# A change to a kernel

A Trainium2 kernel in raw Bass. Each change is traced through the code before it is run; then its result is given, and at the end why.

## The inputs

From the reference program:

~~~python
kernel_name = 'mk_gnn_ffn_d2_gnn_r8_8fb75c'
~~~

The reference program's inputs, by name, type and shape:

~~~text
x: float32 [1250, 512]
src: int32 [20000]
dst: int32 [20000]
edge_weight: float32 [20000]
L0_gnn_eps: float32 []
L0_gnn_W1: float32 [512, 1024]
L0_gnn_b1: float32 [1024]
L0_gnn_g1: float32 [1024]
L0_gnn_be1: float32 [1024]
L0_gnn_W2: float32 [1024, 512]
L0_gnn_b2: float32 [512]
L0_gnn_g2: float32 [512]
L0_gnn_be2: float32 [512]
L0_ffn_gate_w: float32 [1, 512, 8]
L0_ffn_experts: float32 [8, 512, 512]
L1_gnn_weight: float32 [512, 512]
L1_ffn_rw: float32 [7, 512]
L1_ffn_rb: float32 [7]
L1_ffn_w1: float32 [8, 512, 2048]
L1_ffn_b1: float32 [8, 2048]
L1_ffn_w2: float32 [8, 2048, 512]
L1_ffn_b2: float32 [8, 512]
~~~

## The kernel

This version passes the check below. Parts that the changes do not touch are left out, as marked.

~~~python
from contextlib import ExitStack
import numpy as np
import concourse.bass as bass
from concourse import mybir
F32 = mybir.dt.float32
F32R = mybir.dt.float32r
F16 = mybir.dt.float16
BF16 = mybir.dt.bfloat16
I32 = mybir.dt.int32
ACT = mybir.ActivationFunctionType
ALU = mybir.AluOpType
X = mybir.AxisListType.X
N = 1250
D = 512
TR = 125
NT = N // TR
EVEN_ROWS = 112
KD = D // 128
# ... lines 19 to 23 left out
SET = 3
# ... lines 25 to 39 left out
PLACES = 160
NP = NE * PLACES
CH = PLACES // 2
NG = NP // 128
# ... lines 44 to 66 left out
def shape_constants():
# ... lines 68 to 94 left out
    for r, s in enumerate(SHIFTS):
# ... lines 96 to 132 left out
    def wait(self, n=None):
        self.engine.wait_ge(self.semaphore, self.n if n is None else n)
    def then(self, ins):
        n = self.mark(ins)
        self.wait()
        return n
# ... lines 139 to 143 left out
def phase_adjacency(nc, sem, g):
    RING = 3
# ... lines 146 to 165 left out
    E = room("column_onehot", [EB, RING, SET_PAIRS, COLUMNS], F32)
    L = room("low_onehot", [EB, RING, SET_PAIRS, 128], F32)
    LW = room("low_weighted", [EB, RING, SET_PAIRS, 128], F32)
# ... lines 169 to 194 left out
    var = sem("a_var")
    dev = sem("a_dev")
# ... lines 197 to 223 left out
    def bank(n, which):
        return g.psum[:, 2 * (n % RING) + which, 0:SET * COLUMNS]
    def piece(n, which, j):
        return g.psum[:, 2 * (n % RING) + which, j * COLUMNS:(j + 1) * COLUMNS]
# ... lines 228 to 235 left out
    with nc.Block() as block:
        @block.sync
        def _(sp):
# ... lines 239 to 246 left out
            for i in range(0, NT, 2):
                sp.dma_start(g.x_rows[0:EVEN_ROWS, i:i + 2, :], x_tiles[0:EVEN_ROWS, i:i + 2, :]).then_inc(g.x_loaded, 16)
            sp.dma_start(g.x_rows[EVEN_ROWS:TR, :, :], x_tiles[EVEN_ROWS:TR, :, :]).then_inc(g.x_loaded, 16)
        @block.vector
        def _(v):
# ... lines 252 to 256 left out
            s.then(v.tensor_scalar(win_i[:, :], raw_i[:, 1, :], float(WIN_MUL), 0.0, ALU.mult, ALU.add))
# ... lines 258 to 262 left out
            for a in range(4):
                at.spread = s.mark(v.tensor_scalar(spread[:, a, :], g.ones[0:EQ, 0:NW], extent[:, a:a + 1], None,
                                                   ALU.mult))
            v.wait_ge(src_loaded, 16)
            s.then(v.tensor_scalar(scaled_i[:, :], raw_i[:, 0, :], float(SRC_MUL), float(16 << SRC_SHIFT),
                                   ALU.mult, ALU.add))
            s.then(v.tensor_single_scalar(high_i[:, :], scaled_i[:, :], SRC_SHIFT, ALU.logical_shift_right))
            s.mark(v.scalar_tensor_tensor(out=keylow[:, 1, :], in0=high_i[:, :], scalar=-float(TR),
                                          in1=raw_i[:, 0, :], op0=ALU.mult, op1=ALU.add))
            s.then(v.scalar_tensor_tensor(out=part_key[:, :], in0=win_i[:, :], scalar=float(KEY - WIN),
                                          in1=raw_i[:, 1, :], op0=ALU.mult, op1=ALU.add))
            at.keyed = s.mark(v.scalar_tensor_tensor(out=keylow[:, 0, :], in0=high_i[:, :], scalar=float(WIN),
                                                     in1=part_key[:, :], op0=ALU.mult, op1=ALU.add))
# ... lines 276 to 279 left out
            s.then(v.scalar_tensor_tensor(out=meets[:, :], in0=ext[:, 1], scalar=g.rowno[0:NW, :],
                                          in1=meets1[:, :], op0=ALU.is_ge, op1=ALU.mult))
            s.mark(v.scalar_tensor_tensor(out=pick[:, 0, :], in0=meets[:, :], scalar=-256.0,
                                          in1=g.blkno[0:NW, :], op0=ALU.mult, op1=ALU.add))
            s.then(v.tensor_tensor(pick[:, 1, :], meets[:, :], g.blkno[0:NW, :], ALU.mult))
# ... lines 285 to 288 left out
            at.diag = s.mark(v.tensor_scalar(diag[:, :], g.ident[0:NW, 0:NW], lohi[:, 0:1], None, ALU.mult))
# ... lines 290 to 303 left out
            first = [v.alloc_register(f"v_first{j}") for j in range(SET)]
# ... lines 305 to 311 left out
            for n in range(NSETS):
                pairs = pairs_of(n)
                windows = slice(n * SET, n * SET + pairs // SLOTS)
                if n == 0:
                    v.wait_ge(pair_copied, LOW_COPIED)
                if n >= RING:
                    v.wait_ge(used, n - RING + 1)
                shape = [EB, pairs, 128]
                v.tensor_tensor(L[:, n % RING, 0:pairs], g.lows[0:EB, :].unsqueeze(1).to_broadcast(shape),
# ... lines 321 to 330 left out
                v.tensor_tensor(E[:, n % RING, 0:pairs], g.columns[0:EB, :].unsqueeze(1).to_broadcast(shape),
# ... lines 332 to 334 left out
                with v.Fori(0, extra[n % LOAD]) as k:
                    lo = load_first(v, first, n)
# ... lines 337 to 351 left out
                if n in TILE_SET:
# ... lines 353 to 355 left out
                    v.bn_stats(g.stats[:, i, :], g.x_rows[:, i, :]).then_inc(stat, 1)
                if n == DEV_SET - 1:
                    s.mark(v.tensor_scalar(g.eps0[:, :], g.eps0[:, :], 1.0, None, ALU.add))
                    v.wait_ge(stat, NT)
                    for t in range(NT):
                        v.bn_aggr(g.meanvar[:, t, :], g.stats[:, t, :]).then_inc(var, 1)
            v.wait_ge(dev, 1)
            s.then(v.reciprocal(g.rstd[:, :], g.dev[:, :]))
            s.then(v.scalar_tensor_tensor(out=g.shift[:, :], in0=g.meanvar[:, :, 0], scalar=-1.0, in1=g.rstd[:, :],
                                          op0=ALU.mult, op1=ALU.mult))
# ... lines 366 to 368 left out
        def _(t):
            t.sem_inc(more_used, 2)
            t.sem_inc(drained, 2 * RING)
# ... lines 372 to 378 left out
            rows = [keylow[:, 0, :], keylow[:, 1, :], wraw[:, :]]
            for a, of in enumerate(rows):
# ... lines 381 to 392 left out
            for to, of in ((PICK_LOW, rows[1]), (PICK_KEY, rows[0]), (PICK_WEIGHT, rows[2])):
# ... lines 394 to 401 left out
            for n in range(NSETS):
# ... lines 403 to 409 left out
                if n in TILE_SET:
# ... lines 411 to 419 left out
                    for k in range(KD):
                        ins = t.transpose(g.psum[:, 6, k * TR:(k + 1) * TR], g.x_rows[:, i, k * 128:(k + 1) * 128],
# ... lines 422 to 433 left out
                for q in range(pairs):
                    t.matmul(piece(n, 0, q // SLOTS), ones_of(L[:, n % RING, q, :]), ones_of(E[:, n % RING, q, :]),
                             start=q == 0, stop=False, skip_group_check=True)
                by_scalar = (SET_PAIRS - HERE) * n
                for q in range(pairs):
# ... lines 439 to 442 left out
                    ins = t.matmul(piece(n, 1, q // SLOTS), LW[:, n % RING, q, :], E[:, n % RING, q, :],
# ... lines 444 to 460 left out
        def _(q):
            q.wait_ge(pair_copied, WEIGHT_COPIED)
            for n in range(NSETS):
                pairs = pairs_of(n)
                q.wait_ge(low_made, n + 1)
                if n >= RING:
                    q.wait_ge(used, n - RING + 1)
                for p in range(pairs - HERE, pairs):
                    w, u = n * SET + p // SLOTS, p % SLOTS
                    q.tensor_scalar(LW[:, n % RING, p, :], L[:, n % RING, p, :], g.pair_w[:, w, u:u + 1], None,
                                    ALU.mult).then_inc(weighted_here, 1)
        @block.scalar
        def _(a):
            def drain(n):
                a.wait_ge(summed, n + 1)
                windows = pairs_of(n) // SLOTS
                columns = slice(n * SET * WIN, (n * SET + windows) * WIN)
# ... lines 478 to 490 left out
            first = [a.alloc_register(f"a_first{j}") for j in range(SET)]
            m = a.alloc_register("more_weighted_blocks")
            a.reg_mov(m, 1)
            for n in range(NSETS):
# ... lines 495 to 498 left out
                if n >= RING:
                    a.wait_ge(used, n - RING + 1)
                for q in range(pairs - HERE):
                    w, u = n * SET + q // SLOTS, q % SLOTS
                    a.activation(LW[:, n % RING, q, :], L[:, n % RING, q, :], ACT.Copy,
                                 scale=g.pair_w[:, w, u:u + 1]).then_inc(weighted, 1)
                with a.Fori(0, extra[n % LOAD]) as k:
                    lo = load_first(a, first, n)
                    a.wait_ge(more_made, a.snap(m))
                    for j in range(pairs // SLOTS):
                        b = lo[j] + k
                        ins = a.activation(LW_more[:, n % 2, j, :], L_more[:, n % 2, j, :], ACT.Copy,
                                           scale=g.by_block[:, 2, bass.ds(b + SLOTS, 1)])
                    ins.then_inc(more_weighted, 1)
                    a.reg_add(m, m, 1)
                if n in TILE_SET:
                    i = TILE_SET[n]
                    a.wait_ge(x_turned, i + 1)
                    a.wait_ge(x_gated, i)
                    a.activation(xT[:, :, :], g.psum[:, 6, 0:KD * TR].rearrange("p (k c) -> p k c", k=KD),
                                 ACT.Copy).then_inc(x_copied, 1)
                if n == DEV_SET:
                    a.wait_ge(var, NT)
                    a.activation(g.dev[:, :], g.meanvar[:, :, 1], ACT.Sqrt, bias=g.eps_col[0:TR, :]).then_inc(dev, 1)
                if n >= 1:
                    drain(n - 1)
            drain(NSETS - 1)
class NormSteps:
    LAG = 2
# ... lines 528 to 547 stand in the diff
        self.base = -NT
    def next_rows(self):
        self.base += NT
        return self
    def after(self, t):
        return self.base + t + 1
def deviation(a, g, sems, t):
    a.wait_ge(sems.var, sems.after(t))
    a.activation(g.dev[:, t:t + 1], g.meanvar[:, t, 1:2], ACT.Sqrt, bias=g.eps_col[0:TR, :]).then_inc(sems.dev, 1)
def norm_rows(a, g, to, t):
    return a.activation(to[:, t, :], g.x_rows[:, t, :], ACT.Identity, bias=g.shift[:, t:t + 1],
                        scale=g.rstd[:, t:t + 1])
def cut_products(t, out, stat, mov, start, stop, again=False):
    t.matmul(out, stat[0], mov[0], start=start, stop=False, skip_group_check=again)
    t.matmul(out, stat[0], mov[1], start=False, stop=False, skip_group_check=again)
    return t.matmul(out, stat[1], mov[0], start=False, stop=stop, skip_group_check=again)
def bn_scale_shift(v, s, g, var, dev, n, mean, var_ap, bias, gamma, beta, scale, shift, scratch):
    v.tensor_scalar(scratch[0], var_ap, EPS, None, ALU.add).then_inc(var, 1)
    s.then(v.tensor_tensor(scratch[1], mean, bias, ALU.add))
    s.then(v.tensor_tensor(scratch[1], bias, scratch[1], ALU.subtract))
    v.wait_ge(dev, n)
    s.then(v.reciprocal(scratch[3], scratch[2]))
    s.then(v.tensor_tensor(scale, scratch[3], gamma, ALU.mult))
    s.then(v.tensor_tensor(scratch[1], scratch[1], scale, ALU.mult))
def phase_gnn0(nc, sem, g):
# ... lines 573 to 576 left out
    R = g.rows_cut
# ... lines 578 to 591 left out
    r_hi = sem("g0_rhi")
    r_lo = sem("g0_rlo")
    residual = sem("g0_residual")
    scaled = sem("g0_scaled")
    normed = sem("g0_normed")
# ... lines 597 to 618 left out
    def r_at(k, part):
        return R[:, NT - 1 - k, part, :]
# ... lines 621 to 626 left out
    def W2_cut(k, part):
        return W2_first[:, k, part, :] if k < 2 else W2_rest[:, k - 2, part, :]
    with nc.Block() as block:
# ... lines 630 to 643 left out
        def _(q):
            for t in range(NT):
                q.wait_ge(normed, t + 1)
                q.tensor_tensor(g.x_rows[:, t, :], g.x_rows[:, t, :], g.xn[:, t, :], ALU.add).then_inc(residual, 1)
# ... lines 648 to 651 left out
            q.tensor_tensor(g.gate_part[:, :, :], by_tile, g.rstd[:, :].unsqueeze(2).to_broadcast(shape),
                            ALU.mult).then_inc(gate_step, 1)
            q.tensor_tensor(g.gate_base[:, :, :], g.shift[:, :].unsqueeze(2).to_broadcast(shape),
                            gate_sum.unsqueeze(1).to_broadcast(shape), ALU.mult).then_inc(gate_step, 1)
# ... lines 656 to 661 left out
        def _(a):
# ... lines 663 to 668 left out
            def drain1(m):
# ... lines 670 to 672 left out
                for b, (lo, hi) in enumerate(BLOCKS):
                    a.activation(g.h1[:, m, lo:hi], g.psum[:, bank1(m, b), 0:hi - lo], ACT.Relu,
                                 bias=bn.shift[:, m:m + 1], scale=bn.scale[:, m:m + 1]).then_inc(m1_drained, 1)
# ... lines 676 to 688 left out
            for i, (b, k) in enumerate(order0):
# ... lines 690 to 692 left out
                if b == 0:
                    norm_rows(a, g, g.xn, k).then_inc(normed, 1)
                    a.wait_ge(normed, k + 1)
                    a.activation(r_at(k, 0), g.xn[:, k, :], ACT.Identity).then_inc(r_hi, 1)
# ... lines 697 to 714 left out
        def _(t):
            for i, (b, k) in enumerate(order0):
# ... lines 717 to 719 left out
                if b == 0:
                    t.wait_ge(r_lo, k + 1)
                t.wait_ge(cut, i + 1)
                for d in range(KD):
                    ps = g.psum[:, bank0(b, d), 0:hi - lo]
                    f = slice(d * 128, (d + 1) * 128)
# ... lines 726 to 737 left out
            for m in range(KH0):
# ... lines 739 to 743 left out
                for b, (lo, hi) in enumerate(BLOCKS):
                    if m == 0 and b == 2:
                        t.wait_ge(lo_cut, 3 * KD)
                    for k in range(KD):
                        ins = cut_products(t, g.psum[:, bank1(m, b), 0:hi - lo],
# ... lines 749 to 751 left out
            for i, (b, k) in enumerate(order2):
# ... lines 753 to 761 left out
                for d in range(KD):
                    f = slice(d * 128, (d + 1) * 128)
                    ins = cut_products(t, g.psum[:, bank2(b, d), 0:hi - lo], (W2_cut(k, 0)[:, f], W2_cut(k, 1)[:, f]),
# ... lines 765 to 771 left out
        def _(v):
# ... lines 773 to 790 left out
            def norm1(m):
                v.wait_ge(m1_summed, m + 1)
                for b, (lo, hi) in enumerate(BLOCKS):
                    s.mark(v.bn_stats(bn.stats[:, b, :], g.psum[:, bank1(m, b), 0:hi - lo]))
                s.wait()
                s.then(v.bn_aggr(bn.mv[:, :], bn.stats[:, 0:3, :]))
                c = slice(m, m + 1)
# ... lines 798 to 800 left out
                v.tensor_tensor(bn.shift[:, c], bn.b[:, c], g.be1v[:, c], ALU.add).then_inc(m1_scaled, 1)
# ... lines 802 to 814 left out
            for t in range(NT):
                v.wait_ge(r_hi, t + 1)
                v.tensor_tensor(r_at(t, 1), g.xn[:, t, :], r_at(t, 0).bitcast(F32), ALU.subtract).then_inc(r_lo, 1)
            for t in range(NT):
                v.wait_ge(r_lo, t + 1)
                v.wait_ge(residual, t + 1)
                v.tensor_scalar(g.xn[:, t, :], g.xn[:, t, :], g.eps0[0:TR, :], None, ALU.mult).then_inc(scaled, 1)
# ... lines 822 to 838 left out
            for b, (lo, hi) in enumerate(BLOCKS):
                for d in range(KD):
                    v.wait_ge(m2_drained, KD * b + d + 1)
                    s.mark(v.bn_stats(bn.stats[:, d * 3 + b, :], g.yT[:, d, lo:hi]))
            s.wait()
            for d in range(KD):
                s.mark(v.bn_aggr(bn.mv4[:, d, :], bn.stats[:, 3 * d:3 * d + 3, :]))
# ... lines 846 to 849 left out
            v.tensor_tensor(bn.shift[:, 0:KD], bn.b[:, 0:KD], g.be2v[:, :], ALU.add).then_inc(m2_scaled, 1)
# ... lines 851 to 856 left out
def project(g):
    def produce(t, i, out):
        c = slice(i * TR, (i + 1) * TR)
        for k in range(KD):
            ins = cut_products(t, out, (g.gthi[:, k, c], g.gtlo[:, k, c]),
# ... lines 862 to 880 left out
        ins = t.transpose(g.psum[0:TR, turn_bank(i) + 1, j * TR:(j + 1) * TR],
                          g.A1T[0:TR, r, (c0 + j) * TR:(c0 + j + 1) * TR], g.ident[0:TR, 0:TR])
# ... lines 883 to 892 left out
def phase_route(nc, sem, g, produce, rows):
# ... lines 894 to 933 left out
    added = sem("c_added")
    stats = g.norm.next_rows()
    normed = sem("c_normed")
# ... lines 937 to 959 left out
    with nc.Block() as block:
        @block.vector
        def _(v):
            s = g.steps.on(v)
            lo, hi = BLOCKS[0]
            for d in range(KD // 2, KD):
                at.scaled = s.mark(v.tensor_scalar(g.yT[:, d, lo:hi], g.yT[:, d, lo:hi], g.bn.scale[:, d:d + 1],
                                                   g.bn.shift[:, d:d + 1], ALU.mult, ALU.add))
# ... lines 968 to 971 left out
            norm = NormSteps(v, s, g, stats)
            for i in range(NT + NormSteps.LAG):
                if i < NT:
                    v.wait_ge(produced, i + 1)
                    v.tensor_tensor(g.x_rows[:, i, :], g.x_rows[:, i, :], g.psum[0:TR, i % 4, :],
                                    ALU.add).then_inc(added, 1)
                    v.wait_ge(added, i + 1)
# ... lines 979 to 983 left out
                norm.step(i)
            def cut_rest(e, i):
                half = slice(i % 2 * 256, (i % 2 + 1) * 256)
# ... lines 987 to 990 left out
            v.wait_ge(stats.ready, stats.after(NT - 1))
            s.wait()
            s.mark(v.tensor_tensor(gates[:, :, :], gates[:, :, :], g.rstd[:, :].unsqueeze(2).to_broadcast(shape),
                                   ALU.mult))
            s.then(v.tensor_tensor(gate_shift[:, :, :], g.shift[:, :].unsqueeze(2).to_broadcast(shape),
                                   g.x_gates[:, NT * NE:(NT + 1) * NE].unsqueeze(1).to_broadcast(shape), ALU.mult))
            s.then(v.tensor_tensor(gates[:, :, :], gates[:, :, :], gate_shift[:, :, :], ALU.add))
            s.then(v.tensor_scalar(plan[:, :, :], gates[:, :, :], FLOOR, None, ALU.max))
            for i in range(SINKHORN):
# ... lines 1000 to 1002 left out
                s.then(v.reciprocal(rcol[:, :], g.psum[0:TR, 6, 0:NE]))
                s.then(v.tensor_tensor(plan[:, :, :], plan[:, :, :], rcol[:, :].unsqueeze(1).to_broadcast([TR, NT, NE]),
                                       ALU.mult))
                s.then(v.tensor_reduce(rowsum[:, :], plan[:, :, :], X, ALU.add))
                s.then(v.reciprocal(rrow[:, :], rowsum[:, :]))
                s.then(v.tensor_tensor(plan[:, :, :], plan[:, :, :], rrow[:, :].unsqueeze(2).to_broadcast([TR, NT, NE]),
                                       ALU.mult))
# ... lines 1010 to 1012 left out
            for r, shift in enumerate(SHIFTS):
# ... lines 1014 to 1024 left out
                v.tensor_scalar(enough[:, :], count[:, :], g.digits[:, DG_TOP + r:DG_TOP + r + 1], float(2**shift),
                                ALU.is_ge, ALU.mult).then_inc(to_count, 1)
# ... lines 1027 to 1030 left out
            at.threshold = s.mark(v.tensor_scalar(diag[:, :], g.first16[:, :], bits[:, :].bitcast(F32), None, ALU.mult))
# ... lines 1032 to 1038 left out
            def running():
                s.then(v.tensor_tensor_scan(flat(rank[:, :, :]), g.not_first_tile[0:TR, :],
                                            g.psum[0:TR, 6, 0:NE * NT], 0.0, ALU.mult, ALU.add))
# ... lines 1042 to 1044 left out
            s.then(v.tensor_scalar(need[:, :], need[:, :], -1.0, float(TOP), ALU.mult, ALU.add))
            s.then(v.tensor_tensor(rank[:, :, :], rank[:, :, :], need[:, :].unsqueeze(2).to_broadcast([TR, NE, NT]),
                                   ALU.is_le))
            s.then(v.tensor_tensor(rank[:, :, :], rank[:, :, :], equal[:, :, :], ALU.mult))
            s.then(v.tensor_tensor(chosen[:, :, :], above[:, :, :], rank[:, :, :], ALU.add))
            at.active = s.mark(v.scalar_tensor_tensor(out=active[:, :, :], in0=by_expert, scalar=0.5,
                                                      in1=chosen[:, :, :], op0=ALU.is_gt, op1=ALU.mult))
            s.then(v.tensor_reduce(is_out[:, :], chosen[:, :, :].rearrange("p e t -> p t e"), X, ALU.add))
            s.then(v.tensor_scalar(is_out[:, :], is_out[:, :], 1.0, None, ALU.add))
            s.then(v.reciprocal(is_out[:, :], is_out[:, :]))
# ... lines 1055 to 1058 left out
            s.then(v.tensor_tensor(rank[:, :, :], rank[:, :, :], active[:, :, :], ALU.mult))
# ... lines 1060 to 1070 left out
            s.mark(v.tensor_tensor(token_part[:, :, :, :], hot_group[:, :, :].unsqueeze(3).to_broadcast([TR, NT, NG, 2]),
                                   numbers.unsqueeze(2).to_broadcast([TR, NT, NG, 2]), ALU.mult))
# ... lines 1073 to 1075 left out
            s.mark(v.scalar_tensor_tensor(out=g.share[:, :], in0=place[:, :], scalar=1.0, in1=is_out[:, :],
                                          op0=ALU.min, op1=ALU.mult))
# ... lines 1078 to 1082 left out
        def _(t):
# ... lines 1084 to 1096 left out
            for i in range(NT):
# ... lines 1098 to 1102 left out
                if i >= 4:
                    t.wait_ge(added, i - 3)
# ... lines 1105 to 1111 left out
            t.wait_ge(added, NT)
# ... lines 1113 to 1157 left out
        def _(a):
            def apply(b, d):
                lo, hi = BLOCKS[b]
                a.activation(g.yT[:, d, lo:hi], g.yT[:, d, lo:hi], ACT.Relu, bias=g.bn.shift[:, d:d + 1],
# ... lines 1162 to 1169 left out
            for i in range(NT + 2):
                j = i - 2
                if i < NT:
                    deviation(a, g, stats, i)
# ... lines 1174 to 1176 left out
                if 0 <= j < NT:
                    a.wait_ge(stats.ready, stats.after(j))
                    norm_rows(a, g, rows, j).then_inc(normed, 1)
# ... lines 1180 to 1185 left out
                turn_scalar(a, g, turned_a, moved_a, i)
                if i < 2 * KD:
                    cut_w(i // KD, i % KD)
        @block.gpsimd
        def _(q):
            q.wait_ge(tables_in, 16)
            q.tensor_copy(tables16[:, :], tables[:, 0:C_TOKEN - C_Q]).then_inc(tables_cut, 1)
        @block.sync
        def _(sp):
            for e in range(2):
                sp.dma_start(g.eraw[:, e], g.experts[e].rearrange("(k p) d -> p k d", p=128)).then_inc(
                    g.w_loaded[e], 16)
            sp.dma_start(tables[:, :], g.consts_d[:, C_Q:C_END]).then_inc(tables_in, 16)
            for t in range(NT):
                sp.wait_ge(normed, t + 1)
                sp.dma_start(g.c_d[t * TR:(t + 1) * TR, :], g.c_rows[:, t, :]).then_inc(g.c_stored, 16)
            for e in range(2):
                sp.wait_ge(w_lo, len(SHIFTS) * (e + 1))
                sp.dma_start(g.eraw[:, e], g.experts[e + 2].rearrange("(k p) d -> p k d", p=128)).then_inc(
# ... lines 1205 to 1210 stand in the diff
        self.lo_cut = sem("g1_lo")
        self.used = sem("g1_used")
# ... lines 1213 to 1219 stand in the diff
        if i >= self.RING:
            a.wait_ge(self.used, i - self.RING + 1)
        a.activation(g.a1hi[:, i % self.RING, 0:hi - lo], g.A1T[0:TR, k, lo:hi], ACT.Copy).then_inc(self.hi_cut, 1)
    def scalar_drain(self, a, b):
        g, (lo, hi) = self.g, BLOCKS[b]
        a.wait_ge(self.summed, b + 1)
# ... lines 1226 to 1234 stand in the diff
        g, (b, k) = self.g, self.order[i]
        lo, hi = BLOCKS[b]
        v.wait_ge(self.hi_cut, i + 1)
        v.tensor_tensor(g.a1lo[:, i % self.RING, 0:hi - lo], g.A1T[0:TR, k, lo:hi],
                        g.a1hi[:, i % self.RING, 0:hi - lo].bitcast(F32), ALU.subtract).then_inc(self.lo_cut, 1)
    def vector_drain(self, v, b):
        g, (lo, hi) = self.g, BLOCKS[b]
        for d in range(KD):
            v.wait_ge(self.t_hi, b * KD + d + 1)
# ... lines 1244 to 1268 stand in the diff
                         stop=True, skip_group_check=True).then_inc(self.summed, 1)
def phase_experts(nc, sem, g):
    turned = sem("x_turned")
    x_hi = sem("x_hi")
    x_lo = sem("x_lo")
    w_hi = sem("x_whi")
    w_lo = sem("x_wlo")
# ... lines 1276 to 1282 stand in the diff
    normed = sem("x_normed")
    r_hi = sem("x_rhi")
    r_lo = sem("x_rlo")
    w2_in = sem("x_w")
    wt = sem("x_wt")
    wt_hi = sem("x_wt_hi")
    wt_lo = sem("x_wt_lo")
    gather = Gather1(sem, g)
    def arrival(i):
        return i if i < 2 else 1 + i // 2
    def cut_buffers(e):
        return (g.ewhi0, g.ewlo0) if e % 2 == 0 else (g.ewhi1, g.ewlo1)
    with nc.Block() as block:
        @block.gpsimd
        def _(q):
            q.wait_ge(g.c_stored, 16 * NT)
            for i in range(NG):
                q.indirect_dma_start(g.g_rows[:, i, :], None, g.c_d[:, :],
                                     bass.IndirectOffsetOnAxis(ap=g.token_of[:, i:i + 1], axis=0),
                                     bounds_check=N - 1, oob_is_err=False).then_inc(back[arrival(i)], 16)
            for i in range(4):
                q.wait_ge(stored[i], 16 * 4)
            q.wait_ge(x_lo, NG)
# ... lines 1306 to 1312 stand in the diff
                if c % 2 == 0 and 4 <= c // 2 + 3 < NE:
                    e = c // 2 + 3
                    sp.wait_ge(w_lo, e - 3)
                    sp.dma_start(g.eraw[:, e % 2], g.experts[e].rearrange("(k p) d -> p k d", p=128)).then_inc(
                        g.w_loaded[e % 2], 16)
                if c == NG:
                    sp.wait_ge(x_lo, NG)
                    sp.dma_start(g.W_rows[:, :, :], g.gnn1_weight.rearrange("(o p) d -> p o d", p=128)).then_inc(w2_in, 16)
                sp.wait_ge(copied, c + 1)
                sp.dma_start(g.results_d[c * CH:(c + 1) * CH, :], g.y_rows[:, c % 4, :]).then_inc(stored[c % 4], 16)
        @block.scalar
        def _(a):
            def cut_w(e):
                a.wait_ge(g.w_loaded[e % 2], 16 * (e // 2 + 1))
                a.wait_ge(summed, 2 * (e - 1))
                a.activation(cut_buffers(e)[0][:, :, :], g.eraw[:, e % 2], ACT.Copy).then_inc(w_hi, 1)
            def cut_x(i):
                a.wait_ge(turned, i + 1)
                a.activation(g.gxhi[:, :, i * 128:(i + 1) * 128],
                             g.psum[:, i % 4, :].rearrange("p (k c) -> p k c", k=KD), ACT.Copy).then_inc(x_hi, 1)
            cut_x(0)
            cut_x(1)
            for e in range(NE):
                if 1 <= e < NE - 1:
                    cut_w(e + 1)
                for h in range(2):
                    c = 2 * e + h
                    a.wait_ge(summed, c + 1)
                    if c >= 4:
                        a.wait_ge(stored[c % 4], 16 * (c // 4))
                    a.activation(g.y_rows[:, c % 4, :], g.psum[0:CH, 4 + c % 4, :], ACT.Copy).then_inc(copied, 1)
                    if c + 2 < NG:
                        cut_x(c + 2)
# ... lines 1346 to 1358 stand in the diff
        @block.vector
        def _(v):
            def cut_w(e):
                hi, lo = cut_buffers(e)
                v.wait_ge(w_hi, e - 1)
                v.tensor_tensor(lo[:, :, :], g.eraw[:, e % 2], hi[:, :, :].bitcast(F32),
                                ALU.subtract).then_inc(w_lo, 1)
            s = g.steps.on(v)
            def cut_x(i):
                v.wait_ge(x_hi, i + 1)
                c = slice(i * 128, (i + 1) * 128)
                v.tensor_tensor(g.gxlo[:, :, c], g.psum[:, i % 4, :].rearrange("p (k c) -> p k c", k=KD),
                                g.gxhi[:, :, c].bitcast(F32), ALU.subtract).then_inc(x_lo, 1)
            cut_x(0)
            cut_x(1)
            for e in range(NE):
                if 1 <= e < NE - 1:
                    cut_w(e + 1)
                for i in (2 * e + 2, 2 * e + 3):
                    if i < NG:
                        cut_x(i)
            for k in range(KD):
                v.wait_ge(wt_hi, k + 1)
# ... lines 1382 to 1400 stand in the diff
            def turn_x(i):
                t.wait_ge(back[arrival(i)], 16 if i < 2 else 32)
                if i >= 4:
                    t.wait_ge(x_lo, i - 3)
                for k in range(KD):
                    ins = t.transpose(g.psum[:, i % 4, k * 128:(k + 1) * 128],
                                      g.g_rows[:, i, k * 128:(k + 1) * 128], g.ident[:, :])
                ins.then_inc(turned, 1)
            turn_x(0)
            turn_x(1)
            for e in range(NE):
                hi, lo = cut_buffers(e)
                if e >= 2:
                    t.wait_ge(w_lo, e - 1)
                for h in range(2):
                    c = 2 * e + h
                    if h == 0:
                        t.wait_ge(x_lo, -(-(e + 1) * PLACES // 128))
                    if c >= 4:
                        t.wait_ge(copied, c - 3)
                    at = slice(c * CH, (c + 1) * CH)
                    for k in range(KD):
                        ins = cut_products(t, g.psum[0:CH, 4 + c % 4, :], (g.gxhi[:, k, at], g.gxlo[:, k, at]),
                                           (hi[:, k, :], lo[:, k, :]), k == 0, k == KD - 1)
                    ins.then_inc(summed, 1)
                    if c + 2 < NG:
                        turn_x(c + 2)
            t.wait_ge(w2_in, 16)
            for k in range(KD):
                for o in range(KD):
                    ins = t.transpose(g.psum[:, k, o * 128:(o + 1) * 128],
                                      g.W_rows[:, o, k * 128:(k + 1) * 128], g.ident[:, :])
# ... lines 1433 to 1439 stand in the diff
FORMS = 20
WFORMS = 18
def tree_buffers(nc, g, low, middle, high):
    room = Room(nc, low)
    xf_at = room.next
    g.xf = room("f_xT", [128, KD, NPAD], F32)
    over = Room(nc, xf_at)
    g.w2hi = over("w2_hi", [128, 2, 2, D], F32R)
    g.w2lo = over("w2_lo", [128, 2, 2, D], F32R)
    g.b2b = over("b2_by_token", [128, 2, D], F32)
    room.next = max(room.next, over.next)
    sums_at = room.next
    g.xlo = room("x_forms_lo", [128, FORMS, TBW], F32R)
    g.xsum = Room(nc, sums_at)("x_forms", [128, FORMS, TBW], F32)
    late_at = room.next
    g.xhi_late = room("x_forms_hi_late", [128, FORMS // 2, TBW], F32R)
    g.xpart = Room(nc, late_at)("x_parts", [128, FORMS // 2, TBW], F32)
    g.low_end = room.next
    def weight_forms(room, n):
        hi = room(f"w1_forms_hi{n}", [128, WFORMS, 128], F32R)
        at = room.next
        lo = room(f"w1_forms_lo{n}", [128, WFORMS, 128], F32R)
# ... lines 1462 to 1484 left out
def counts(names):
    return {name: i + 1 for i, name in enumerate(names.split())}
def phase_tree(nc, sem, g, produce, rows):
    LAG = 3
# ... lines 1489 to 1494 left out
    added = sem("f_added")
    stats = g.norm.next_rows()
    normed = sem("f_normed")
# ... lines 1498 to 1537 left out
    FORM_AT = {form: i for i, form in enumerate(FORM_ORDER)}
    SUMS = counts("A B F8 E F16 F F1 F5 H I F6 C F11 F7 F18 G F15 F10 F3 F14 F9 F13 F17 F4 F19 F2 F12")
    PART_AT = {name: 2 + i for i, name in enumerate("HICGEFAB")}
# ... lines 1541 to 1570 left out
    def tile_blocks(i):
        return [b for b, (lo, hi) in enumerate(TBLOCKS) if lo < (i + 1) * TR and hi > i * TR]
# ... lines 1573 to 1580 left out
    def store_out(eng, i):
        eng.wait_ge(y_added, y_count(LASTQ, i))
        for lo, hi in ((0, EVEN_ROWS), (EVEN_ROWS, TR)):
            eng.dma_start(g.out[i * TR + lo:i * TR + hi, :], g.x_rows[lo:hi, i, :]).then_inc(out_stored, 16)
# ... lines 1585 to 1591 left out
    def part(name):
# ... lines 1593 to 1596 left out
    with nc.Block() as block:
# ... lines 1598 to 1633 left out
        def _(q):
# ... lines 1635 to 1670 left out
            q.tensor_tensor(g.pairs[:, :, :].rearrange("p t (n b) -> p t n b", n=2),
                            g.branch[:, :, :, 0:1].to_broadcast([TR, NT, 2, 2]), by_node[:, :, 1:3, :],
                            ALU.mult).then_inc(leaf_step, 1)
            q.wait_ge(leaf_step, 1)
            q.tensor_tensor(g.leaf[:, :, :].rearrange("p t (n b) -> p t n b", n=4),
                            g.pairs[:, :, :].unsqueeze(3).to_broadcast([TR, NT, 4, 2]), by_node[:, :, 3:7, :],
                            ALU.mult).then_inc(leaf_made, 1)
# ... lines 1678 to 1680 left out
        def _(a):
            def form_highs(p, *after):
                for name in after:
# ... lines 1684 to 1702 left out
            for i in range(NT + 3):
                j = i - 2
                if 0 <= j < NT:
                    a.wait_ge(stats.ready, stats.after(j))
                    norm_rows(a, g, rows, j).then_inc(normed, 1)
# ... lines 1708 to 1713 left out
                if i < NT:
                    deviation(a, g, stats, i)
# ... lines 1716 to 1821 left out
        def _(t):
            def turn(i):
                t.wait_ge(normed, i + 1)
                if i >= 3:
                    t.wait_ge(moved, i - 2)
                for k in range(KD):
                    ins = t.transpose(g.psum[:, turned_bank(i), k * TR:(k + 1) * TR],
                                      rows[:, i, k * 128:(k + 1) * 128], g.ident[0:TR, 0:TR])
# ... lines 1830 to 1844 left out
            def multiply(G, bank, form, start=False):
# ... lines 1846 to 1848 left out
                return cut_products(t, g.psum[:, bank, 0:TBW], (g.whi[G % 2][:, w, :], g.wlo[G % 2][:, w, :]),
                                    (form_high(at, at + 1)[:, 0, :], g.xlo[:, at, :]), start, True, again=not start)
            def second(Q, i, ms):
                at = slice(i * TR, (i + 1) * TR)
                for m in ms:
# ... lines 1854 to 1862 left out
                    ins = cut_products(t, g.psum[0:TR, i % Y_BANKS, :], (hhi[:, m, at], hlo[:, m, at]),
# ... lines 1864 to 1924 left out
            for i in range(NT):
                if i >= 4:
                    t.wait_ge(added, i - 3)
                produce(t, i, g.psum[0:TR, i % 4, :]).then_inc(produced, 1)
                if i >= LAG:
                    turn(i - LAG)
# ... lines 1931 to 1941 left out
            t.wait_ge(added, 8)
            plain(0, 1)
            turn(9)
            t.wait_ge(added, NT)
# ... lines 1946 to 1971 left out
        def _(v):
# ... lines 1973 to 2040 left out
            def add_b2(Q):
                e = Q // 4
                if Q == 0:
                    v.wait_ge(leaf_made, 1)
                    v.wait_ge(normed, NT)
                if Q % 4 == 0:
                    v.wait_ge(b2_in, 16 * (e + 1))
                for i in B2_TILES[Q % 4]:
# ... lines 2049 to 2052 left out
                    v.scalar_tensor_tensor(out=g.x_rows[:, i, :], in0=g.b2b[0:TR, e % 2, :],
                                           scalar=g.leaf[:, i, e:e + 1], in1=g.x_rows[:, i, :],
                                           op0=ALU.mult, op1=ALU.add).then_inc(b2_added, 1)
            def add_y(Q, i):
# ... lines 2057 to 2062 left out
                v.scalar_tensor_tensor(out=g.x_rows[:, i, :], in0=g.psum[0:TR, i % Y_BANKS, :],
                                       scalar=g.leaf[:, i, e:e + 1], in1=g.x_rows[:, i, :],
                                       op0=ALU.mult, op1=ALU.add).then_inc(y_added, 1)
# ... lines 2066 to 2072 left out
            def less_both(to, a, b):
                v.scalar_tensor_tensor(out=to, in0=a, scalar=-1.0, in1=b, op0=ALU.mult,
# ... lines 2075 to 2082 left out
            norm = NormSteps(v, s, g, stats)
            v.memset(g.xf[:, :, N:NPAD], 0.0).then_inc(x_pad, 1)
            for i in range(NT + LAG):
                if i < NT:
                    v.wait_ge(produced, i + 1)
                    v.tensor_tensor(g.x_rows[:, i, :], g.x_rows[:, i, :], g.psum[0:TR, i % 4, :],
                                    ALU.add).then_inc(added, 1)
                    v.wait_ge(added, i + 1)
                norm.step(i)
                if i == 5:
                    w_rest(1)
                if i == 10:
                    v.wait_ge(moved, 7)
                    less_both(part("A"), x_block(3, 2), x_block(3, 1))
                if i == 11:
                    v.wait_ge(x_sum, SUMS["A"])
                    total(part("B"), part("A"), ALU.subtract, x_block(2, 2))
                    total(form_sum(8), x_block(2, 2), ALU.add, x_block(3, 2))
                    total(part("E"), part("A"), ALU.add, x_block(1, 2))
            v.wait_ge(x_sum, SUMS["E"])
            less_both(form_sum(16), x_block(1, 1), part("E"))
            total(part("F"), part("B"), ALU.subtract, x_block(2, 1))
# ... lines 2105 to 2110 left out
            total(part("H"), form_sum(5), ALU.subtract, part("A"))
            v.wait_ge(x_sum, SUMS["H"])
            total(part("I"), part("H"), ALU.add, x_block(0, 1))
            v.wait_ge(x_sum, SUMS["I"])
            total(form_sum(6), x_block(0, 2), ALU.add, part("I"))
            total(part("C"), x_block(1, 1), ALU.subtract, form_sum(1))
            v.wait_ge(x_sum, SUMS["C"])
            total(form_sum(11), part("B"), ALU.add, part("C"))
            total(form_sum(7), part("F"), ALU.subtract, x_block(2, 0))
            v.wait_ge(x_sum, SUMS["F7"])
            total(form_sum(18), part("A"), ALU.subtract, form_sum(7))
            total(part("G"), form_sum(5), ALU.subtract, x_block(0, 0))
            v.wait_ge(x_sum, SUMS["G"])
            total(form_sum(15), x_block(3, 0), ALU.subtract, part("G"))
# ... lines 2125 to 2134 left out
            total(form_sum(17), part("A"), ALU.subtract, form_sum(3))
            total(form_sum(4), x_block(3, 2), ALU.subtract, form_sum(9))
            total(form_sum(19), form_sum(1), ALU.subtract, part("F"))
# ... lines 2138 to 2222 left out
def gnn_ffn_kernel(nc, x, src, dst, edge_weight, gnn0_eps, gnn0_W1, gnn0_b1, gnn0_g1, gnn0_be1, gnn0_W2,
                   gnn0_b2, gnn0_g2, gnn0_be2, gate_w, experts, gnn1_weight, rw, rb, w1, b1, w2, b2,
                   consts_d, bits_d, out):
    with ExitStack() as ctx:
        def sem(name):
            return ctx.enter_context(nc.semaphore(name))
# ... lines 2229 to 2235 left out
        g.psum = ctx.enter_context(nc.psum_tensor("psum", [128, 8, 512], F32))
        g.x_loaded, g.W2_loaded = sem("x_loaded"), sem("W2_loaded")
        g.steps = Steps(sem("vector_steps"))
        g.norm = NormSems(sem)
# ... lines 2240 to 2266 left out
        g.share = keep("share", [TR, NT], F32)
        g.token_of = keep("token_of_place", [128, NG], I32)
        g.place_from = keep("place_from", [TR, NT], I32)
        g.stats = keep("stats", [TR, NT, 6], F32)
        g.meanvar = keep("meanvar", [TR, NT, 2], F32)
        g.dev = keep("dev", [TR, NT], F32)
        g.shift = keep("norm_shift", [TR, NT], F32)
        g.eps_col = keep("eps_col", [128, 1], F32)
        g.rstd = keep("rstd", [TR, NT], F32)
        bn = g.bn = Record()
        bn.stats = keep("bn_stats", [128, 12, 6], F32)
# ... lines 2278 to 2284 left out
        bn.shift = keep("bn_shift", [128, KH0], F32)
        g.route_small = keep.next
        assert keep.next + 32 * 20 <= X_AT, keep.next
        g.x_rows = Room(nc, X_AT)("x_rows", [TR, NT, D], F32)
# ... lines 2289 to 2305 left out
        g.rows_cut = room("xn_hi_lo", [TR, NT, 2, D], F32R)
# ... lines 2307 to 2329 left out
        g.gxhi = room("xT_by_place_hi", [128, KD, NP], F32R)
        g.gxlo = room("xT_by_place_lo", [128, KD, NP], F32R)
# ... lines 2332 to 2335 left out
        g.fetched_rows = Room(nc, fetched_at)("fetched_rows", [TR, NT, D], F32)
        g.c_d = nc.dram_tensor("c_rows_d", (N, D), F32).ap()
        g.results_d = nc.dram_tensor("expert_results_d", (NP, D), F32).ap()
# ... lines 2339 to 2342 left out
        g.xn1 = Room(nc, room.next)("d_rows", [TR, NT, D], F32)
# ... lines 2344 to 2350 left out
        g.r1hi = room("d_rows_hi", [TR, NT, D], F32R)
        f_rows_at = room.next - ROWS
        g.r1lo = room("d_rows_lo", [TR, NT, D], F32R)
        g.a1hi = room("A1_hi", [TR, 3, BW], F32R)
        g.a1lo = room("A1_lo", [TR, 3, BW], F32R)
# ... lines 2356 to 2385 left out
~~~

## The check

Each version is built for the chip and then run in the instruction-level simulator with its race detector on. The run must end, and the outputs must be finite and agree with the reference within bounds. A version can fail by a data race, a semaphore race, a deadlock, NaN or inf, wrong values, a read of memory that it has not written, or a refusal by the build. The simulator fills memory that was never written with NaN and refuses most reads of bytes that still belong to an earlier tile.

## Change 1, to the kernel above

~~~diff
--- before.py
+++ after.py
@@ -528,20 +528,27 @@
     def __init__(self, v, s, g, sems):
         self.v, self.s, self.g, self.sems = v, s, g, sems
         self.stat = {}
-    def step(self, i):
+    def alone(self, i):
+        v, s, g = self.v, self.s, self.g
+        s.then(v.bn_stats(g.stats[:, i, :], g.x_rows[:, i, :]))
+        v.bn_aggr(g.meanvar[:, i, :], g.stats[:, i, :]).then_inc(self.sems.var, 1)
+        self.finish(i)
+    def finish(self, t):
+        v, g = self.v, self.g
+        v.wait_ge(self.sems.dev, self.sems.after(t))
+        v.reciprocal(g.rstd[:, t:t + 1], g.dev[:, t:t + 1]).then_inc(self.sems.inverse, 1)
+        v.wait_ge(self.sems.inverse, self.sems.after(t))
+        v.scalar_tensor_tensor(out=g.shift[:, t:t + 1], in0=g.meanvar[:, t, 0:1], scalar=-1.0,
+                               in1=g.rstd[:, t:t + 1], op0=ALU.mult, op1=ALU.mult).then_inc(self.sems.ready, 1)
+    def step(self, i, first=0):
         v, s, g = self.v, self.s, self.g
         if i < NT:
             self.stat[i] = s.mark(v.bn_stats(g.stats[:, i, :], g.x_rows[:, i, :]))
-        if 0 <= i - 1 < NT:
+        if first <= i - 1 < NT:
             s.wait(self.stat[i - 1])
             v.bn_aggr(g.meanvar[:, i - 1, :], g.stats[:, i - 1, :]).then_inc(self.sems.var, 1)
-        if 0 <= i - self.LAG < NT:
-            t = i - self.LAG
-            v.wait_ge(self.sems.dev, self.sems.after(t))
-            v.reciprocal(g.rstd[:, t:t + 1], g.dev[:, t:t + 1]).then_inc(self.sems.inverse, 1)
-            v.wait_ge(self.sems.inverse, self.sems.after(t))
-            v.scalar_tensor_tensor(out=g.shift[:, t:t + 1], in0=g.meanvar[:, t, 0:1], scalar=-1.0,
-                                   in1=g.rstd[:, t:t + 1], op0=ALU.mult, op1=ALU.mult).then_inc(self.sems.ready, 1)
+        if first <= i - self.LAG < NT:
+            self.finish(i - self.LAG)
 class NormSems:
     def __init__(self, sem):
         self.var, self.dev, self.inverse, self.ready = (sem("norm_" + n) for n in ("var", "dev", "inverse", "ready"))
@@ -1205,6 +1212,7 @@
                     g.w_loaded[e], 16)
 class Gather1:
     RING = 3
+    EARLY = 3
     def __init__(self, sem, g):
         self.g = g
         self.hi_cut = sem("g1_hi")
@@ -1213,7 +1221,10 @@
         self.summed = sem("g1_summed")
         self.t_hi = sem("g1_thi")
         self.t_lo = sem("g1_tlo")
-        self.order = [(b, k) for b in range(3) for k in range(NT)]
+        both = [(b, k) for k in range(NT - 2) for b in range(2)]
+        self.order = both + [(b, k) for b in range(2) for k in (NT - 2, NT - 1)] + [(2, k) for k in range(NT)]
+    def chunks_behind(self, k):
+        return range(2 * k + 1, 2 * k + 3) if k else ()
     def scalar_chunk(self, a, i):
         g, (b, k) = self.g, self.order[i]
         lo, hi = BLOCKS[b]
@@ -1226,9 +1237,10 @@
         for d in range(KD):
             a.activation(g.gthi[:, d, lo:hi], g.psum[:, b % 2 * 4 + d, 0:hi - lo], ACT.Copy).then_inc(self.t_hi, 1)
     def scalar_rest(self, a):
-        for i in range(NT, 3 * NT):
-            if i % NT == 2:
-                self.scalar_drain(a, i // NT - 1)
+        self.scalar_drain(a, 0)
+        for i in range(2 * NT + 1, 3 * NT):
+            if i == 2 * NT + 2:
+                self.scalar_drain(a, 1)
             self.scalar_chunk(a, i)
         self.scalar_drain(a, 2)
     def vector_chunk(self, v, i):
@@ -1244,25 +1256,37 @@
             v.tensor_tensor(g.gtlo[:, d, lo:hi], g.psum[:, b % 2 * 4 + d, 0:hi - lo],
                             g.gthi[:, d, lo:hi].bitcast(F32), ALU.subtract).then_inc(self.t_lo, 1)
     def vector_rest(self, v):
-        for i in range(NT, 3 * NT):
-            if i % NT == 3:
-                self.vector_drain(v, i // NT - 1)
+        self.vector_drain(v, 0)
+        for i in range(2 * NT + 1, 3 * NT):
+            if i == 2 * NT + 2:
+                self.vector_drain(v, 1)
             self.vector_chunk(v, i)
         self.vector_drain(v, 2)
-    def tensor(self, t, rows_cut):
+    def tensor(self, t, rows_hi, rows_lo):
         g = self.g
         for i, (b, k) in enumerate(self.order):
             lo, hi = BLOCKS[b]
-            if b == 0:
-                t.wait_ge(rows_cut, k + 1)
-            if k == 0 and b == 2:
+            moving = (g.a1hi[:, i % self.RING, 0:hi - lo], g.a1lo[:, i % self.RING, 0:hi - lo])
+            def out(d):
+                return g.psum[:, b % 2 * 4 + d, 0:hi - lo]
+            def rows(part, d):
+                return part[:, k, d * 128:(d + 1) * 128]
+            if b == 2 and k == 0:
                 t.wait_ge(self.t_lo, KD)
             t.wait_ge(self.lo_cut, i + 1)
-            for d in range(KD):
-                f = slice(d * 128, (d + 1) * 128)
-                ins = cut_products(t, g.psum[:, b % 2 * 4 + d, 0:hi - lo], (g.r1hi[:, k, f], g.r1lo[:, k, f]),
-                                   (g.a1hi[:, i % self.RING, 0:hi - lo], g.a1lo[:, i % self.RING, 0:hi - lo]),
-                                   k == 0, k == NT - 1)
+            if i == 0:
+                t.wait_ge(rows_hi, 1)
+                for d in range(KD):
+                    t.matmul(out(d), rows(g.r1hi, d), moving[0], start=True, stop=False)
+                    t.matmul(out(d), rows(g.r1hi, d), moving[1], start=False, stop=False)
+                t.wait_ge(rows_lo, 1)
+                for d in range(KD):
+                    ins = t.matmul(out(d), rows(g.r1lo, d), moving[0], start=False, stop=False)
+            else:
+                if b == 0:
+                    t.wait_ge(rows_lo, k + 1)
+                for d in range(KD):
+                    ins = cut_products(t, out(d), (rows(g.r1hi, d), rows(g.r1lo, d)), moving, k == 0, k == NT - 1)
             ins.then_inc(self.used, 1)
             if k == NT - 1:
                 t.matmul(g.psum[:, b % 2 * 4 + 3, 0:2], g.zeros[:, :], g.zeros[:, 0:2], start=False,
@@ -1276,7 +1300,10 @@
     summed = sem("x_summed")
     copied = sem("x_copied")
     stored = [sem("x_stored0"), sem("x_stored1"), sem("x_stored2"), sem("x_stored3")]
-    fetched = [sem(f"x_fetched{i}") for i in range(NT // 2)]
+    FETCHES = ((0,), (1,), (2, 3), (4, 5), (6, 7), (8, 9))
+    DIRECT = 2
+    fetched = [sem(f"x_fetched{i}") for i in range(len(FETCHES))]
+    fetch_of = {t: i for i, tiles in enumerate(FETCHES) for t in tiles}
     back = [sem(f"x_back{i}") for i in range(NG // 2 + 1)]
     added = sem("x_added")
     stats = g.norm.next_rows()
@@ -1306,7 +1333,7 @@
             for t in range(NT):
                 q.indirect_dma_start(g.fetched_rows[:, t, :], None, g.results_d[:, :],
                                      bass.IndirectOffsetOnAxis(ap=g.place_from[:, t:t + 1], axis=0),
-                                     bounds_check=NP - 1, oob_is_err=False).then_inc(fetched[t // 2], 16)
+                                     bounds_check=NP - 1, oob_is_err=False).then_inc(fetched[fetch_of[t]], 16)
         @block.sync
         def _(sp):
             for c in range(2 * NE):
@@ -1346,13 +1373,22 @@
             for k in range(KD):
                 a.wait_ge(wt, k + 1)
                 a.activation(g.WThi[:, k, :], g.psum[:, k, :], ACT.Copy).then_inc(wt_hi, 1)
-            for t in range(NT + 2):
-                if t >= 2:
+            for i in range(4):
+                a.wait_ge(stored[i], 16 * 4)
+            for i in range(gather.EARLY):
+                gather.scalar_chunk(a, i)
+            for t in range(DIRECT):
+                deviation(a, g, stats, t)
+                a.wait_ge(stats.ready, stats.after(t))
+                norm_rows(a, g, g.r1hi, t).then_inc(r_hi, 1)
+            for t in range(DIRECT, NT + 2):
+                if t >= DIRECT + 2:
                     a.wait_ge(stats.ready, stats.after(t - 2))
                     norm_rows(a, g, g.xn1, t - 2).then_inc(normed, 1)
-                    a.wait_ge(normed, t - 1)
+                    a.wait_ge(normed, t - 2 - DIRECT + 1)
                     a.activation(g.r1hi[:, t - 2, :], g.xn1[:, t - 2, :], ACT.Copy).then_inc(r_hi, 1)
-                    gather.scalar_chunk(a, t - 2)
+                for i in gather.chunks_behind(t - 2):
+                    gather.scalar_chunk(a, i)
                 if t < NT:
                     deviation(a, g, stats, t)
             gather.scalar_rest(a)
@@ -1382,19 +1418,33 @@
                 v.tensor_tensor(g.WTlo[:, k, :], g.psum[:, k, :], g.WThi[:, k, :].bitcast(F32),
                                 ALU.subtract).then_inc(wt_lo, 1)
             norm = NormSteps(v, s, g, stats)
-            for t in range(NT + 3):
+            def add_fetched(t):
+                v.wait_ge(fetched[fetch_of[t]], 16 * len(FETCHES[fetch_of[t]]))
+                v.scalar_tensor_tensor(out=g.x_rows[:, t, :], in0=g.fetched_rows[:, t, :],
+                                       scalar=g.share[:, t:t + 1], in1=g.x_rows[:, t, :],
+                                       op0=ALU.mult, op1=ALU.add).then_inc(added, 1)
+                v.wait_ge(added, t + 1)
+            def rows_lo(t):
+                v.wait_ge(r_hi, t + 1)
+                v.tensor_tensor(g.r1lo[:, t, :], g.xn1[:, t, :], g.r1hi[:, t, :].bitcast(F32),
+                                ALU.subtract).then_inc(r_lo, 1)
+            for i in range(gather.EARLY):
+                gather.vector_chunk(v, i)
+            for t in range(DIRECT):
+                add_fetched(t)
+                norm.alone(t)
+                v.wait_ge(stats.ready, stats.after(t))
+                s.then(v.tensor_scalar(g.xn1[:, t, :], g.x_rows[:, t, :], g.rstd[:, t:t + 1], g.shift[:, t:t + 1],
+                                       ALU.mult, ALU.add))
+                rows_lo(t)
+            for t in range(DIRECT, NT + 3):
                 if t < NT:
-                    v.wait_ge(fetched[t // 2], 32)
-                    v.scalar_tensor_tensor(out=g.x_rows[:, t, :], in0=g.fetched_rows[:, t, :],
-                                           scalar=g.share[:, t:t + 1], in1=g.x_rows[:, t, :],
-                                           op0=ALU.mult, op1=ALU.add).then_inc(added, 1)
-                    v.wait_ge(added, t + 1)
-                norm.step(t)
-                if t >= 3:
-                    v.wait_ge(r_hi, t - 2)
-                    v.tensor_tensor(g.r1lo[:, t - 3, :], g.xn1[:, t - 3, :], g.r1hi[:, t - 3, :].bitcast(F32),
-                                    ALU.subtract).then_inc(r_lo, 1)
-                    gather.vector_chunk(v, t - 3)
+                    add_fetched(t)
+                norm.step(t, DIRECT)
+                if t - 3 >= DIRECT:
+                    rows_lo(t - 3)
+                for i in gather.chunks_behind(t - 3):
+                    gather.vector_chunk(v, i)
             gather.vector_rest(v)
         @block.tensor
         def _(t):
@@ -1433,7 +1483,7 @@
                 ins.then_inc(wt, 1)
             t.wait_ge(wt_lo, KD)
             t.wait_ge(copied, 2 * NE)
-            gather.tensor(t, r_lo)
+            gather.tensor(t, r_hi, r_lo)
 PAIRS = HID1 // 256
 STEPS = 48
 NPAD = 3 * TBW
~~~

### Trace

1. The diff, hunk by hunk.
   - `NormSteps`: `alone` and `finish` are new, `step` gains `first`. It touches `g.stats`, `meanvar`, `dev`, `rstd`, `shift` and the norm semaphores.
   - `Gather1`: `EARLY = 3`, a new `order`, a new `chunks_behind`. This changes ring slots of `a1hi`/`a1lo` and the meaning of the `hi_cut`, `lo_cut` and `used` counts.
   - `scalar_rest`/`vector_rest`: they drain block 0 first, then run chunks 21 to 29.
   - `tensor`: takes `rows_hi` and `rows_lo`; chunk 0 is split; PSUM banks are `b % 2 * 4 + d`.
   - `phase_experts`: six `fetched` semaphores, `FETCHES`, `DIRECT = 2`.
   - gpsimd: increments `fetched[fetch_of[t]]`.
   - scalar: waits on `stored`, makes early chunks, writes `r1hi` directly for tiles 0 and 1, then loops t = 2..11.
   - vector: early chunks, tiles 0 and 1 alone, then a loop t = 2..12.
   - tensor call: passes `r_hi, r_lo`.

2. The order table, NT = 10. `both` gives (0,0),(1,0),(0,1),(1,1)...(1,7), indices 0 to 15. Then (0,8),(0,9),(1,8),(1,9) are 16 to 19, and (2,0)..(2,9) are 20 to 29. `chunks_behind(k)` gives 2k+1 and 2k+2: k=1 gives 3,4 and k=9 gives 19,20. With 0,1,2 early and 21..29 in the rest, each chunk occurs once if k runs 0..9.

3. Norm counts. `alone(0)` waits for `bn_stats` through `s.then`, raises `var`, then waits on `dev`. Scalar's `deviation(…, 0)` waits on `var` and raises `dev`, after which it waits on `ready`. Vector's reciprocal raises `inverse`, and its shift, after a wait on that, raises `ready`. No cycle is formed, since scalar's early chunks need only `stored`. Tile 2 has its `bn_stats` at `step(2, 2)`, its aggregate at i = 3 and its finish at i = 4, so `first` excludes tiles 0 and 1 exactly.

4. Direct tiles. `norm_rows(a, g, g.r1hi, t)` raises `r_hi`; vector writes `xn1` with `s.then`, and `rows_lo(t)` waits `r_hi` at t + 1 before subtracting. `xn1` tile 0 therefore has a writer before its read. The `normed` count: at t = 4 the first increment makes 1, and the wait is 4 - 2 - 2 + 1 = 1; at t = 11 it is 8 of 8. These match.

5. Fetches. Tiles 0 and 1 each have their own semaphore with a wait of 16; pairs wait for 32, the full sum of both DMAs. The Trainium skill's DMA page says only the full count means the data landed, and each wait is for the full sum.

6. Early chunks. Can they overwrite live bytes? Scalar first waits `a.wait_ge(stored[i], 16 * 4)` for all four, so the sixteen results have been computed, copied and stored, and it has passed `wt` to KD. Vector's `a1lo` writes follow through `hi_cut`. The address layout is partly left out; what is printed orders the last expert users ahead of these writes.

7. Scalar's loop. At t = 2, `chunks_behind(0)` is `()`. At t = 3 it gives 3 and 4, waiting `used` at 1 and 2. At t = 11 it gives 19 and 20. The argument is `t - 2`, from 0 to 9, so scalar makes every chunk once.

8. Vector's loop, by hand. It is `for t in range(DIRECT, NT + 3)`, so t = 2..12, and the argument is `t - 3`, from -1 to 9. What does -1 give? The line is `return range(2 * k + 1, 2 * k + 3) if k else ()`. Only k = 0 is falsy; k = -1 is true and gives `range(-1, 1)`, that is chunks -1 and 0. The guard `if t - 3 >= DIRECT:` covers only `rows_lo(t - 3)`; the `for` after it is outside. So vector runs two extra chunks at t = 2.

9. Extra chunk -1. `self.order[-1]` is (2, 9). The wait is `hi_cut` at 0, which holds. The slot is -1 % 3 = 2. Vector writes `a1lo` slot 2 with the A1T chunk (2,9) minus `a1hi` slot 2, which holds the high part of chunk 2, (0,1). Then it raises `lo_cut` to 4.
   Tensor reads `a1lo` slot 2 for chunk 2 once `lo_cut` reaches 3 and `r_lo` reaches 2. Both were already reached before t = 2, after the early loop and the DIRECT loop. Is this overwrite ordered against that read? `vector_chunk` waits only on `hi_cut`, and at t = 2 vector waits on `fetched[2]`, `added` and nothing of `used`. Nothing makes vector wait for tensor's chunk 2. The write and the read are unordered.

10. Extra chunk 0. It waits `hi_cut` at 1, already true, reads `a1hi` slot 0 and rewrites `a1lo` slot 0, raising `lo_cut` to 5. Tensor's chunk 0 may still be reading `a1lo` slot 0. Scalar's chunk 3 rewrites `a1hi` slot 0 after `used` reaches 1, while vector's extra read has no part in that count. A second unordered pair stands here.

11. Later consequences. `lo_cut` now runs two ahead. Tensor's chunk 3 waits for 4, which the spurious chunk -1 supplies, so it may read `a1hi` and `a1lo` slot 0 before their chunk 3 data exists. Every later chunk has the same slack, and the last wait for 30 is met early out of 32. This gives more races and, on most schedules, finite wrong sums. No wait is starved, so the counts alone cause no deadlock.

12. The remaining places. The b = 0 groups use banks 0 to 3 and b = 1 groups banks 4 to 7, each opened by its own `start` at k = 0. They do not clear each other's bits, since the PSUM page confines a clear to the output's bank. Block 2 returns to banks 0 to 3 only after `t.wait_ge(self.t_lo, KD)`. `scalar_drain(a, 0)` and `vector_drain(v, 0)` come before chunk 21, and chunk 20 needs only `used` 18, so the drains close. The split of chunk 0 computes the same three products, with `r_hi` and `r_lo` waits in order.

13. Weighing. The overrun from `chunks_behind(-1)` is built on every schedule. It first appears as vector writing ring slots that tensor may be reading, with no wait between. Wrong values would follow if the race were not reported, but with the detector on the unordered access is met first. The forecast is a data race on the `a1lo`/`a1hi` ring.

Verdict before the run: it fails with a data race (chance of passing: 3 in 100).

### Result

The version failed with a data race.

~~~text
RaceCondition: Single-core race (core 0)
WRITE(A1_lo_8295) without proper synchronization with prior op READ(A1_lo_8295) which is PE instruction #2076, but this WRITE is only synchronized with PE instructions through #2044.
Prior Instruction I-9222 :  PE Matmult out=[dt.float32@psum_set+1024:[[4096, 128], [1, 418]]] in=[dt.float32r@A1_lo_8295_set+836:[[1254, 125], [1, 418]], dt.float32r@d_rows_hi_8292_set+768:[[5120, 125], [1, 128]]] start_tensor_calc=False stop_tensor_calc=False tile_size=(128, 128) tile_position=(0, 0) 
Current Instruction I-8717 : DVE TensorTensor wait:S[g1_hi]>=0 out=[dt.float32r@A1_lo_8295_set+836:[[1254, 125], [1, 416]]] in=[dt.float32@A1T_82_set+12354:[[12800, 125], [1, 416]], dt.float32@A1_hi_8294_set+836:[[1254, 125], [1, 416]]] op=AluOpType.subtract  update:S[g1_lo]++1
~~~

## Trying a fix

Step 9 found it: DVE's wait on `g1_hi` >= 0 marks chunk -1, whose 416 columns at `A1_lo` offset 836 meet PE #2076's 418-column read, DVE having followed PE only through #2044. `chunks_behind` must be empty below zero too; scalar never passes a negative number.

~~~diff
--- before.py
+++ after.py
@@ -1225,5 +1225,5 @@
         self.order = both + [(b, k) for b in range(2) for k in (NT - 2, NT - 1)] + [(2, k) for k in range(NT)]
     def chunks_behind(self, k):
-        return range(2 * k + 1, 2 * k + 3) if k else ()
+        return range(2 * k + 1, 2 * k + 3) if k > 0 else ()
     def scalar_chunk(self, a, i):
         g, (b, k) = self.g, self.order[i]
~~~

With -1 and 0 both giving no chunks, vector makes 0 to 2 early, 3 to 20 in its loop and 21 to 29 in the rest, so `lo_cut` again equals the chunks made and ends at 30. The waits on `used` up to 18 close with `r_lo` 10 raised before vector's chunks 19 and 20. The remaining risk is a left-out address overlap with the early ring writes, or a second fault hidden by this stop; both look small. Chance of passing: 90 in 100.

The patched version passed the check.

The run confirms that no fault was hidden behind the race in the simulator; the patched version was not run on a chip. The patch cures the fault: the two chunks out of turn are gone, and no wait, overlap or part of the change is given up. An `if t >= 3:` over vector's `chunks_behind` loop would mend it too; a guard of `t - 3 >= DIRECT` would lose chunks 3 and 4.

## Why change 1 failed

The rule comes from the code: where the caller's guard is gone, a helper that stands in for a guarded call has to return nothing for every excluded argument that can still reach it, and `if k` excludes only zero. Before change 1, `gather.vector_chunk(v, t - 3)` stood under `if t >= 3`, so no negative number reached it.

A chip could be harmed: the Trainium skill's architecture page calls unsynchronised access by parallel engines a real hazard. The two extra increments of `lo_cut` also let tensor's chunk 3 pass its wait for 4 early. Not run on a chip.

The trace in hindsight. The forecast was right. Step 8 decided it by putting t - 3 = -1 into `if k`, and step 9 named the pair that the message reports. Step 10 wrongly sets scalar's chunk 3 against vector's extra read as unordered: scalar reaches chunk 3 only after `deviation(a, g, stats, 2)`, which waits for the `var` of tile 2 that vector raises at t = 3, behind that read. Step 11 gives every later chunk the same slack; that holds for the count `lo_cut`, but not every chunk can be read early by it: tensor's chunk 4, (0,2), also waits for `r_lo` at 3, which vector raises only after it has made chunk 4. Step 6 leans on an address layout that is partly left out, as it says. The other pair of step 10 (tensor's chunk 0 against vector's write of `a1lo` slot 0) and the early reads of step 11 are likely by the code, but the message names neither; the patched version has neither, since both come from the extra chunks. Its pass also settles, for the simulator, the norm, fetch, early-chunk and bank doubts of steps 3 to 7 and 12.

To carry over. When a loop's start is lowered or a helper replaces a guarded call, evaluate the helper at the first trip's argument on every engine, including negative values, since `if k` excludes only zero.
